# A change to a kernel

A Trainium2 kernel in Tile for eight cores. Each change is traced through the code before it is run; then its result is given, and at the end why.

## The inputs

From the reference program:

~~~python
kernel_name = 'mk_recurrent_d1_jaxref_r4_1e742a'
~~~

The reference program's inputs, by name, type and shape, before any split over the cores:

~~~text
L0_attn_hidden_states: bfloat16 [8, 512, 256]
L0_attn_Wq: bfloat16 [256, 256]
L0_attn_bq: bfloat16 [256]
L0_attn_Wk: bfloat16 [256, 256]
L0_attn_bk: bfloat16 [256]
L0_attn_Wv: bfloat16 [256, 256]
L0_attn_bv: bfloat16 [256]
L0_attn_dist_emb: bfloat16 [511, 16]
L0_attn_Wo: bfloat16 [256, 256]
L0_attn_bo: bfloat16 [256]
L0_attn_ln_gamma: bfloat16 [256]
L0_attn_ln_beta: bfloat16 [256]
L0_ffn_g1: bfloat16 [256]
L0_ffn_be1: bfloat16 [256]
L0_ffn_mix_w: bfloat16 [256, 256]
L0_ffn_mix_b: bfloat16 [256]
L0_ffn_g2: bfloat16 [256]
L0_ffn_be2: bfloat16 [256]
L0_ffn_router_w: bfloat16 [256, 8]
L0_ffn_w1: bfloat16 [8, 256, 1024]
L0_ffn_b1: bfloat16 [8, 1024]
L0_ffn_w2: bfloat16 [8, 1024, 256]
L0_ffn_b2: bfloat16 [8, 256]
~~~

## The kernel

This version passes the check below.

~~~python
import concourse.bass as bass
from concourse import mybir
BF = mybir.dt.bfloat16
F32 = mybir.dt.float32
ALU = mybir.AluOpType
ACT = mybir.ActivationFunctionType
PSUM = bass.MemoryType.PSUM
DRAM = bass.MemoryType.DRAM
S, E, H, D = 512, 256, 16, 16
NE, F = 8, 1024
TT = S // 128
NB, BS = 23, 64
NSLOT = 1536
I32 = mybir.dt.int32
PE = mybir.EngineType.PE
def input_shard_spec():
    return {"L0_attn_hidden_states": (("core_a", "core_b", "hbm"), None, None)}
def kernel(tc, ins, outs):
    nc = tc.nc
    out = outs[0]
    I = {k.replace("L0_attn_", "").replace("L0_ffn_", "f_"): v for k, v in ins.items()}
    ctx = []
    def pool(name, bufs=1, **kw):
        p = tc.tile_pool(name=name, bufs=bufs, **kw)
        v = p.__enter__()
        ctx.append(p)
        return v
    cst = pool("cst")
    wk = pool("wk", 2)
    att = pool("att")
    sm = pool("sm", 4)
    dr = pool("dr", space=DRAM)
    rt = pool("rt")
    up = pool("up", 2)
    qbp = pool("qbp", 2)
    tmp_cm = tc.tile_pool(name="tmp", bufs=1)
    tmp = tmp_cm.__enter__()
    x_sb = cst.tile([128, TT, E], BF, name="x_sb")
    for t in range(0, TT, 2):
        (nc.sync if t == 0 else nc.scalar).dma_start(out=x_sb[:, t:t + 2, :], in_=I["hidden_states"][0, 128 * t:128 * t + 256, :].rearrange("(t p) e -> p t e", p=128))
    ext = dr.tile([1040, 16], BF, name="ext")
    de = I["dist_emb"]
    nc.sync.dma_start(out=ext[256:767], in_=de[0:511])
    nc.sync.dma_start(out=ext[0:256], in_=de[255:511])
    nc.sync.dma_start(out=ext[767:1040], in_=de[510:511].to_broadcast([273, 16]))
    def load_w(nm, eng):
        t = cst.tile([128, 2, E], BF, name="w_" + nm)
        eng.dma_start(out=t[:], in_=I[nm].rearrange("(k p) e -> p k e", p=128))
        return t
    wkk = load_w("Wk", nc.scalar)
    wq = load_w("Wq", nc.scalar)
    b16, brow = {}, {}
    for nm in ("bk", "bq"):
        t = tmp.tile([16, 16], BF, name="b16" + nm)
        nc.sync.dma_start(out=t[:], in_=I[nm].rearrange("(h d) -> h d", d=16))
        b16[nm] = t
        t = tmp.tile([4, 2, 2, 32], BF, name="brow" + nm)
        for s in range(2):
            nc.sync.dma_start(out=t[:, s], in_=I[nm].rearrange("(u w c) -> w u c", u=2, c=32))
        brow[nm] = t
    L = tmp.tile([128, 8, 128], BF, name="L")
    v = ext[0:1024]
    nc.scalar.dma_start(out=L[:], in_=bass.AP(v.tensor, v.offset, [[16, 128], [2048, 8], [1, 128]]))
    wv = load_w("Wv", nc.sync)
    def load_bc(nm, eng):
        t = cst.tile([128, E], BF, name="bc_" + nm)
        eng.dma_start(out=t[:], in_=I[nm].rearrange("(o e) -> o e", o=1).to_broadcast([128, E]))
        return t
    bv = load_bc("bv", nc.sync)
    g1, be1 = [load_bc(n, nc.sync) for n in ("f_g1", "f_be1")]
    wmix = load_w("f_mix_w", nc.sync)
    mixb, g2, be2 = [load_bc(n, nc.sync) for n in ("f_mix_b", "f_g2", "f_be2")]
    rw = cst.tile([128, 2, NE], BF, name="rw")
    nc.sync.dma_start(out=rw[:], in_=I["f_router_w"].rearrange("(p k) e -> p k e", k=2))
    wo = load_w("Wo", nc.sync)
    bo, lng, lnb = [load_bc(n, nc.sync) for n in ("bo", "ln_gamma", "ln_beta")]
    b1n = cst.tile([NE, F], BF, name="b1n")
    nc.sync.dma_start(out=b1n[:], in_=I["f_b1"][:, :])
    b2n = cst.tile([NE, E], BF, name="b2n")
    nc.sync.dma_start(out=b2n[:], in_=I["f_b2"][:, :])
    w1 = cst.tile([128, NE, 2, F], BF, name="w1")
    w2 = cst.tile([128, NE, 8, E], BF, name="w2")
    for e in range(0, NE, 2):
        nc.sync.dma_start(out=w1[:, e:e + 2], in_=I["f_w1"][e:e + 2].rearrange("e (k p) f -> p e k f", p=128))
    for e in range(0, NE, 2):
        nc.sync.dma_start(out=w2[:, e:e + 2], in_=I["f_w2"][e:e + 2].rearrange("e (k p) d -> p e k d", p=128))
    ones = cst.tile([128, 128], BF, name="ones")
    nc.vector.memset(ones[:], 1.0)
    wz = {}
    for nm in ("bk", "bq"):
        z = tmp.tile([128, 2, H, 48], BF, name="wz" + nm)
        nc.vector.memset(z[:], 0.0)
        wz[nm] = z
    mhalf = cst.tile([128, 4], F32, name="mhalf")
    nc.vector.memset(mhalf[:], -0.5)
    ident = cst.tile([128, 128], BF, name="ident")
    nc.gpsimd.affine_select(out=ident[:], in_=ones[:], pattern=[[-1, 128]], compare_op=ALU.is_equal, fill=0.0, base=0, channel_multiplier=1)
    anti = tmp.tile([128, 128], BF, name="anti")
    nc.gpsimd.affine_select(out=anti[:], in_=ones[:], pattern=[[1, 128]], compare_op=ALU.is_equal, fill=0.0, base=-127, channel_multiplier=1)
    identf = cst.tile([128, 128], F32, name="identf")
    nc.vector.tensor_copy(identf[:], ident[:])
    onesx = tmp.tile([128, 8, 16], BF, name="onesx")
    nc.vector.memset(onesx[:], 1.0)
    def band(nm, step, base):
        m0 = tmp.tile([128, 8, 16], BF, name=nm + "0")
        nc.gpsimd.affine_select(out=m0[:], in_=onesx[:], pattern=[[step, 8], [0, 16]], compare_op=ALU.is_ge, fill=0.0, base=base, channel_multiplier=1)
        m1 = cst.tile([128, 8, 16], BF, name=nm)
        nc.gpsimd.affine_select(out=m1[:], in_=m0[:], pattern=[[-step, 8], [0, 16]], compare_op=ALU.is_ge, fill=0.0, base=15 - base, channel_multiplier=-1)
        return m1
    maskk = band("maskk", 16, -112)
    maskq = band("maskq", -16, 0)
    par = cst.tile([128, 2], F32, name="par")
    nc.vector.tensor_reduce(out=par[:], in_=maskq[:, :, 0].rearrange("p (a b) -> p b a", b=2), axis=mybir.AxisListType.X, op=ALU.add)
    psW = pool("psW", 2, space=PSUM)
    psS = pool("psS", 1, space=PSUM)
    psC = pool("psC", 1, space=PSUM)
    psM = pool("psM", 1, space=PSUM)
    def mbank():
        return psM.tile([128, 512], F32, name="psm")
    def wbank():
        return psW.tile([128, 512], F32, name="psw")
    def sbank(s):
        return psS.tile([128, 2, 64, 8], F32, name=f"sp{s}")
    def pow_mhalf(ap):
        nc.gpsimd.tensor_tensor(out=ap, in0=ap, in1=mhalf[:, 0:ap.shape[1]], op=ALU.pow)
    def stats(mv, src):
        st = sm.tile([128, 6], F32, name="st")
        nc.vector.bn_stats(out=st[:], in_=src)
        nc.vector.bn_aggr(out=mv, in_=st[:])
    def layernorm(dst, src, eps):
        mv = sm.tile([128, 2], F32, name="mv")
        stats(mv[:], src)
        rs = sm.tile([128, 1], F32, name="rs")
        nc.vector.tensor_scalar(out=rs[:], in0=mv[:, 1:2], scalar1=eps, scalar2=None, op0=ALU.add)
        pow_mhalf(rs[:])
        nc.vector.tensor_scalar(out=dst, in0=src, scalar1=mv[:, 0:1], scalar2=rs[:], op0=ALU.subtract, op1=ALU.mult)
    warm = mbank()
    for i in range(64):
        nc.tensor.matmul(warm[:, 0:128], lhsT=ones[:], rhs=ones[:], start=True, stop=True)
    acc = cst.tile([128, TT, E], F32, name="acc")
    sout = cst.tile([128, TT, E], F32, name="sout")
    xnb = tmp.tile([128, TT, E], BF, name="xnb")
    xnT = cst.tile([128, 2, S], BF, name="xnT")
    mv4 = cst.tile([128, TT, 2], F32, name="mv4")
    rs4 = cst.tile([128, TT], F32, name="rs4")
    for t in range(TT):
        stats(mv4[:, t, :], x_sb[:, t, :])
    nc.vector.tensor_scalar(out=rs4[:], in0=mv4[:, :, 1], scalar1=1e-5, scalar2=None, op0=ALU.add)
    pow_mhalf(rs4[:])
    for t in range(TT):
        nc.vector.tensor_scalar(out=xnb[:, t, :], in0=x_sb[:, t, :], scalar1=mv4[:, t, 0:1], scalar2=rs4[:, t:t + 1], op0=ALU.subtract, op1=ALU.mult)
    for k in range(2):
        ps = wbank()
        for t in range(TT):
            nc.tensor.matmul(ps[:, 128 * t:128 * t + 128], lhsT=xnb[:, t, 128 * k:128 * k + 128], rhs=ident[:], start=True, stop=True)
        nc.scalar.copy(xnT[:, k, :], ps[:])
    C, bias16, bcol = {}, {}, {}
    for nm, w in (("bk", wkk), ("bq", wq)):
        b16r = tmp.tile([16, 8, 16], BF, name="b16r" + nm)
        nc.vector.tensor_copy(b16r[:], b16[nm][:].unsqueeze(1).to_broadcast([16, 8, 16]))
        ps = mbank()
        nc.tensor.matmul(ps[:, 0:16], lhsT=b16r[:].rearrange("p i d -> p (i d)"), rhs=ident[0:16, 0:16], start=True, stop=True)
        nc.tensor.matmul(ps[:, 16:20], lhsT=brow[nm][:].rearrange("w s u c -> w (s u c)"), rhs=ident[0:4, 0:4], start=True, stop=True)
        t = tmp.tile([128, 20], F32, name="bias16" + nm)
        nc.vector.tensor_copy(t[:], ps[:, 0:20])
        bias16[nm] = t
    Qb, QB = {}, {}
    Kb = att.tile([128, 64, 8, 16], BF, name="Kb")
    for nm, w in (("bk", wkk), ("bq", wq)):
        for k in range(2):
            nc.vector.tensor_copy(wz[nm][:, k, :, 16:32], w[:, k].rearrange("p (h d) -> p h d", d=16))
    for nm in ("bk", "bq"):
        z = wz[nm]
        Cc = att.tile([128, 64, H], BF, name="C" + nm)
        for u in range(2):
            ps = sbank(u)
            pf = ps[:].rearrange("p u l h -> p (u l h)")
            for h in range(8):
                for k in range(2):
                    for j2 in range(2):
                        for g in range(4):
                            j = 2 * g + j2
                            if nm == "bk":
                                j = 7 - j
                            nc.tensor.matmul(pf[32 * g:32 * g + 32, 64 * h:64 * h + 64], lhsT=z[:, k, 8 * u + h, 16 - 16 * j2:48 - 16 * j2], rhs=xnT[:, k, j::8],
                                             start=(h == 0 and k == 0 and j2 == 0), stop=(h == 7 and k == 1 and j2 == 1), tile_position=(0, 32 * g))
            nc.vector.tensor_tensor(out=Cc[:, :, 8 * u:8 * u + 8], in0=pf[:, 0:512].rearrange("p (h a) -> p a h", a=64),
                                    in1=bias16[nm][:, 8 * u:8 * u + 8].unsqueeze(1).to_broadcast([128, 64, 8]), op=ALU.add)
        C[nm] = Cc
    def expand(nm, c, eng):
        Cc = C[nm]
        if nm == "bk":
            mask, dst = maskk, Kb[:, 16 * c:16 * c + 16]
        else:
            Qb[c] = qbp.tile([128, 16, 8, 16], BF, name="Qb")
            mask, dst = maskq, Qb[c][:]
        eng.tensor_tensor(out=dst,
                          in0=Cc[:, 16 * c:16 * c + 16].unsqueeze(2).to_broadcast([128, 16, 8, 16]),
                          in1=mask[:].unsqueeze(1).to_broadcast([128, 16, 8, 16]), op=ALU.mult)
    expand("bk", 0, nc.vector)
    expand("bq", 0, nc.vector)
    U = att.tile([128, 1024], BF, name="U")
    UR = att.tile([128, 1024], BF, name="UR")
    for T in range(0, 8, 2):
        ps = mbank()
        for q in range(2):
            nc.tensor.matmul(ps[:, 128 * q:128 * q + 128], lhsT=L[:, T + q, :], rhs=ident[:], start=True, stop=True)
            nc.tensor.matmul(ps[:, 384 - 128 * q:512 - 128 * q], lhsT=L[:, T + q, :], rhs=anti[:], start=True, stop=True)
        nc.scalar.copy(U[:, 128 * T:128 * T + 256], ps[:, 0:256])
        nc.scalar.copy(UR[:, 128 * (6 - T):128 * (6 - T) + 256], ps[:, 256:512])
    kT = att.tile([128, 4, S], BF, name="kT")
    pbias = cst.tile([128, 4, 2], F32, name="pbias")
    nc.vector.tensor_tensor(out=pbias[:], in0=bias16["bq"][:, 16:20].unsqueeze(2).to_broadcast([128, 4, 2]), in1=par[:].unsqueeze(1).to_broadcast([128, 4, 2]), op=ALU.mult)
    wp = {}
    for nm, w in (("bk", wkk), ("bq", wq)):
        p_ = cst.tile([128, 2, 4, 2, 2, 32], BF, name="wp" + nm)
        for k in range(2):
            for s in range(2):
                nc.gpsimd.tensor_copy(p_[:, k, :, s].rearrange("p w u c -> p u w c"), w[:, k].rearrange("p (u w c) -> p u w c", u=2, c=32))
        wp[nm] = p_
    for w in range(4):
        ps = wbank()
        for k in range(2):
            nc.tensor.matmul(ps[:], lhsT=wp["bk"][:, k, w].rearrange("p s u c -> p (s u c)"), rhs=xnT[:, k, :], start=(k == 0), stop=(k == 1))
        nc.scalar.activation(kT[:, w, :], ps[:], ACT.Identity, bias=bias16["bk"][:, 16 + w:17 + w], scale=1.0)
    def make_QB(a):
        QB[a] = qbp.tile([128, 4, 128, 2], BF, name="QB")
        ps = mbank()
        for w in range(4):
            for k in range(2):
                nc.tensor.matmul(ps[:, 128 * w:128 * w + 128], lhsT=wp["bq"][:, k, w].rearrange("p s u c -> p (s u c)"), rhs=xnT[:, k, 128 * a:128 * a + 128], start=(k == 0), stop=(k == 1))
        for e in range(2):
            nc.vector.scalar_tensor_tensor(out=QB[a][:, :, :, e], in0=ps[:].rearrange("p (w l) -> p w l", w=4), scalar=par[:, e:e + 1],
                                           in1=pbias[:, :, e:e + 1].to_broadcast([128, 4, 128]), op0=ALU.mult, op1=ALU.add)
    make_QB(0)
    V = att.tile([128, TT, H, 17], BF, name="V")
    nc.gpsimd.memset(V[:], 1.0)
    def make_v(t):
        ps = mbank()
        for k in range(2):
            nc.tensor.matmul(ps[:, 0:E], lhsT=xnT[:, k, 128 * t:128 * t + 128], rhs=wv[:, k, :], start=(k == 0), stop=(k == 1))
        nc.vector.tensor_tensor(out=V[:, t, :, 0:16], in0=ps[:, 0:E].rearrange("p (h d) -> p h d", d=16), in1=bv[:].rearrange("p (h d) -> p h d", d=16), op=ALU.add)
    for t in range(TT):
        nc.vector.tensor_scalar(out=acc[:, t, :], in0=x_sb[:, t, :], scalar1=mv4[:, t, 0:1], scalar2=rs4[:, t:t + 1], op0=ALU.subtract, op1=ALU.mult)
        nc.gpsimd.tensor_tensor(out=sout[:, t, :], in0=acc[:, t, :], in1=bo[:], op=ALU.add)
    n2b = cst.tile([128, TT, E], BF, name="n2b")
    comb = cst.tile([128, TT, NE], F32, name="comb")
    mka = cst.tile([128, TT, NE], F32, name="mka")
    rwf = cst.tile([128, 2, NE], F32, name="rwf")
    nc.gpsimd.tensor_copy(rwf[:], rw[:])
    rsn = cst.tile([128, TT], F32, name="rsn")
    nc.vector.tensor_tensor(out=rsn[:], in0=rs4[:], in1=rs4[:], op=ALU.mult)
    nc.vector.tensor_tensor(out=rsn[:], in0=rsn[:], in1=mv4[:, :, 1], op=ALU.mult)
    nc.vector.tensor_scalar(out=rsn[:], in0=rsn[:], scalar1=1e-5, scalar2=None, op0=ALU.add)
    pow_mhalf(rsn[:])
    def ffn_front(t):
        n1 = wk.tile([128, E], F32, name="n1")
        nc.vector.scalar_tensor_tensor(out=n1[:], in0=acc[:, t, :], scalar=rsn[:, t:t + 1], in1=g1[:], op0=ALU.mult, op1=ALU.mult)
        nc.vector.tensor_tensor(out=n1[:], in0=n1[:], in1=be1[:], op=ALU.add)
        n1b = wk.tile([128, E], BF, name="n1b")
        nc.vector.tensor_copy(n1b[:], n1[:])
        n1T = wk.tile([128, 2, 128], BF, name="n1T")
        ps = mbank()
        for k in range(2):
            nc.tensor.matmul(ps[:, 128 * k:128 * k + 128], lhsT=n1b[:, 128 * k:128 * k + 128], rhs=ident[:], start=True, stop=True)
        nc.vector.tensor_copy(n1T[:].rearrange("p k t -> p (k t)"), ps[:, 0:256])
        nc.gpsimd.tensor_tensor(out=n1[:], in0=n1[:], in1=acc[:, t, :], op=ALU.add)
        nc.gpsimd.tensor_tensor(out=n1[:], in0=n1[:], in1=mixb[:], op=ALU.add)
        ps = mbank()
        for k in range(2):
            nc.tensor.matmul(ps[:, 0:E], lhsT=n1T[:, k, :], rhs=wmix[:, k, :], start=(k == 0), stop=(k == 1))
        nc.vector.tensor_tensor(out=acc[:, t, :], in0=n1[:], in1=ps[:, 0:E], op=ALU.add)
        n2 = wk.tile([128, E], F32, name="n2")
        layernorm(n2[:], acc[:, t, :], 1e-5)
        nc.vector.tensor_tensor(out=n2[:], in0=n2[:], in1=g2[:], op=ALU.mult)
        nc.vector.tensor_tensor(out=n2[:], in0=n2[:], in1=be2[:], op=ALU.add)
        ps = mbank()
        for k in range(2):
            nc.tensor.matmul(ps[:, 128 * k:128 * k + 128], lhsT=n2[:, k::2], rhs=identf[:], start=True, stop=True)
        n2Tf = wk.tile([128, 2, 128], F32, name="n2Tf")
        nc.vector.tensor_copy(n2Tf[:].rearrange("p k t -> p (k t)"), ps[:, 0:256])
        nc.gpsimd.tensor_copy(n2b[:, t, :], n2[:])
        ps = mbank()
        for k in range(2):
            nc.tensor.matmul(ps[:, 0:NE], lhsT=n2Tf[:, k, :], rhs=rwf[:, k, :], start=(k == 0), stop=(k == 1))
        lg = sm.tile([128, NE], F32, name="lg")
        nc.vector.tensor_copy(lg[:], ps[:, 0:NE])
        m8 = sm.tile([128, 8], F32, name="m8")
        i8 = sm.tile([128, 8], mybir.dt.uint32, name="i8")
        nc.vector.max_with_indices(out_max=m8[:], out_indices=i8[:], in_=lg[:])
        i2 = sm.tile([128, 2], F32, name="i2")
        nc.vector.tensor_copy(i2[:], i8[:, 0:2])
        nm = sm.tile([128, 1], F32, name="nm")
        nc.vector.tensor_scalar(out=nm[:], in0=m8[:, 0:1], scalar1=-1.0, scalar2=None, op0=ALU.mult)
        ex = sm.tile([128, NE], F32, name="ex")
        sme = sm.tile([128, 1], F32, name="sme")
        nc.scalar.activation(ex[:], lg[:], ACT.Exp, bias=nm[:], scale=1.0, accum_out=sme[:])
        rse = sm.tile([128, 1], F32, name="rse")
        nc.vector.reciprocal(rse[:], sme[:])
        mk = sm.tile([128, NE], F32, name="mk")
        nc.vector.tensor_scalar(out=mk[:], in0=iota8[:], scalar1=i2[:, 0:1], scalar2=None, op0=ALU.is_equal)
        nc.vector.scalar_tensor_tensor(out=mka[:, t, :], in0=iota8[:], scalar=i2[:, 1:2], in1=mk[:], op0=ALU.is_equal, op1=ALU.add)
        nc.vector.scalar_tensor_tensor(out=comb[:, t, :], in0=ex[:], scalar=rse[:], in1=mka[:, t, :], op0=ALU.mult, op1=ALU.mult)
        cb = sm.tile([128, NE], BF, name="cb")
        nc.vector.tensor_copy(cb[:], comb[:, t, :])
        ps = mbank()
        nc.tensor.matmul(ps[0:NE, 0:128], lhsT=cb[:], rhs=ident[:], start=True, stop=True)
        cbT = sm.tile([NE, 128], BF, name="cbT")
        nc.vector.tensor_copy(cbT[:], ps[0:NE, 0:128])
        ps = mbank()
        nc.tensor.matmul(ps[:, 0:E], lhsT=cbT[:], rhs=b2n[:], start=True, stop=True)
        nc.vector.tensor_tensor(out=acc[:, t, :], in0=ps[:, 0:E], in1=acc[:, t, :], op=ALU.add)
    iot = cst.tile([128, 32], I32, name="iot")
    nc.gpsimd.iota(iot[:], pattern=[[1, 32]], base=0, channel_multiplier=0)
    iop = cst.tile([128, 1], I32, name="iop")
    nc.gpsimd.iota(iop[:], pattern=[[0, 1]], base=0, channel_multiplier=1)
    iotf = cst.tile([128, 32], F32, name="iotf")
    nc.gpsimd.tensor_copy(iotf[:], iot[:])
    iopf = cst.tile([128, 1], F32, name="iopf")
    nc.gpsimd.tensor_copy(iopf[:], iop[:])
    iota8 = iotf[:, 0:NE]
    iota64 = cst.tile([128, NE], F32, name="iota64")
    nc.gpsimd.tensor_scalar(out=iota64[:], in0=iota8, scalar1=float(BS), scalar2=None, op0=ALU.mult)
    tri = cst.tile([128, 128], BF, name="tri")
    nc.gpsimd.affine_select(out=tri[:], in_=ones[:], pattern=[[1, 128]], compare_op=ALU.is_ge, fill=0.0, base=-1, channel_multiplier=-1)
    ones8 = cst.tile([128, NE, NE], F32, name="ones8")
    nc.gpsimd.memset(ones8[:], 1.0)
    tri8 = cst.tile([128, NE, NE], F32, name="tri8")
    nc.gpsimd.affine_select(out=tri8[:], in_=ones8[:], pattern=[[1, NE], [-1, NE]], compare_op=ALU.is_ge, fill=0.0, base=0, channel_multiplier=0)
    zer = cst.tile([128, E], BF, name="zer")
    nc.gpsimd.memset(zer[:], 0.0)
    Xs = dr.tile([NSLOT, E], BF, name="Xs")
    nc.sync.dma_start(out=Xs[:, :].rearrange("(p c) e -> p c e", p=128), in_=zer[:].unsqueeze(1).to_broadcast([128, 12, E]))
    Ys = dr.tile([NSLOT, E], BF, name="Ys")
    idx = cst.tile([128, TT, 2], I32, name="idx")
    wgt = cst.tile([128, TT, 2], F32, name="wgt")
    ei = cst.tile([1, NB], I32, name="ei")
    b1g = cst.tile([128, 8, NB], F32, name="b1g")
    nT = cst.tile([128, 2, NSLOT], BF, name="nT")
    X = mybir.AxisListType.X
    def route():
        mb = rt.tile([128, TT, NE], BF, name="mb")
        nc.vector.tensor_copy(mb[:], mka[:])
        ps = mbank()
        first = True
        for t in range(TT):
            for u in range(t + 1):
                nc.tensor.matmul(ps[:, NE * t:NE * t + NE], lhsT=(tri if u == t else ones)[:], rhs=mb[:, u, :], start=first, stop=False)
                first = False
        for u in range(TT):
            nc.tensor.matmul(ps[:, 32:32 + NE], lhsT=ones[:], rhs=mb[:, u, :], start=False, stop=(u == TT - 1))
        pc = rt.tile([128, TT + 1, NE], F32, name="pc")
        nc.vector.tensor_copy(pc[:].rearrange("p t e -> p (t e)"), ps[:, 0:40])
        cmp = rt.tile([128, NE, NE], F32, name="cmp")
        nc.vector.tensor_tensor(out=cmp[:], in0=pc[:, TT, :].unsqueeze(2).to_broadcast([128, NE, NE]), in1=iota64[:].unsqueeze(1).to_broadcast([128, NE, NE]), op=ALU.is_gt)
        nb = rt.tile([128, NE], F32, name="nb")
        nc.vector.tensor_reduce(out=nb[:], in_=cmp[:], axis=X, op=ALU.add)
        nc.vector.tensor_tensor(out=cmp[:], in0=nb[:].unsqueeze(1).to_broadcast([128, NE, NE]), in1=tri8[:], op=ALU.mult)
        inc = rt.tile([128, NE], F32, name="inc")
        nc.vector.tensor_reduce(out=inc[:], in_=cmp[:], axis=X, op=ALU.add)
        exc = rt.tile([128, NE], F32, name="exc")
        nc.vector.tensor_tensor(out=exc[:], in0=inc[:], in1=nb[:], op=ALU.subtract)
        nc.vector.tensor_scalar(out=exc[:], in0=exc[:], scalar1=float(BS), scalar2=1.0, op0=ALU.mult, op1=ALU.add)
        val = rt.tile([128, TT, NE], F32, name="val")
        nc.vector.tensor_tensor(out=val[:], in0=pc[:, 0:TT, :], in1=exc[:].unsqueeze(1).to_broadcast([128, TT, NE]), op=ALU.add)
        nc.vector.tensor_tensor(out=val[:], in0=val[:], in1=mka[:], op=ALU.mult)
        v8 = rt.tile([128, TT, 8], F32, name="v8")
        for t in range(TT):
            nc.vector.max(out=v8[:, t, :], in_=val[:, t, :])
        nc.vector.tensor_scalar(out=idx[:], in0=v8[:, :, 0:2], scalar1=-1.0, scalar2=None, op0=ALU.add)
        prev = []
        for t in range(TT):
            for c in range(2):
                i = nc.gpsimd.indirect_dma_start(out=Xs[:, :], out_offset=bass.IndirectOffsetOnAxis(ap=idx[:, t, c:c + 1], axis=0), in_=n2b[:, t, :], in_offset=None)
                for p in prev:
                    tc.declare_no_dep(i.ins, p.ins, reason="unique rows")
                prev.append(i)
        cj = rt.tile([128, NB, NE], F32, name="cj")
        nc.vector.tensor_tensor(out=cj[:], in0=inc[:].unsqueeze(1).to_broadcast([128, NB, NE]), in1=iotf[:, 0:NB].unsqueeze(2).to_broadcast([128, NB, NE]), op=ALU.is_le)
        ej = rt.tile([128, NB], F32, name="ej")
        nc.vector.tensor_reduce(out=ej[:], in_=cj[:], axis=X, op=ALU.add)
        nc.vector.tensor_scalar(out=ej[:], in0=ej[:], scalar1=float(NE - 1), scalar2=None, op0=ALU.min)
        nc.vector.tensor_copy(ei[:], ej[0:1, :])
        oh = rt.tile([NE, NB], BF, name="oh")
        nc.vector.tensor_scalar(out=oh[:], in0=ej[0:NE, :], scalar1=iopf[0:NE, :], scalar2=None, op0=ALU.is_equal)
        ps = mbank()
        for ft in range(8):
            nc.tensor.matmul(ps[:, NB * ft:NB * ft + NB], lhsT=b1n[:, 128 * ft:128 * ft + 128], rhs=oh[:], start=True, stop=True)
        nc.vector.tensor_copy(b1g[:].rearrange("p f j -> p (f j)"), ps[:, 0:8 * NB])
        for c in range(2):
            nc.vector.tensor_tensor(out=cj[:, 0:TT], in0=val[:], in1=v8[:, :, c:c + 1].to_broadcast([128, TT, NE]), op=ALU.is_equal)
            nc.vector.scalar_tensor_tensor(out=cj[:, 0:TT], in0=cj[:, 0:TT], scalar=0.5, in1=comb[:], op0=ALU.mult, op1=ALU.mult)
            nc.vector.tensor_reduce(out=wgt[:, :, c], in_=cj[:, 0:TT], axis=X, op=ALU.add)
        for c in range(0, 12, 2):
            Xg = up.tile([128, 2, E], BF, name="Xg")
            nc.sync.dma_start(out=Xg[:], in_=Xs[128 * c:128 * c + 256, :].rearrange("(c p) e -> p c e", p=128))
            ps = mbank()
            for k in range(2):
                for q in range(2):
                    nc.tensor.matmul(ps[:, 256 * k + 128 * q:256 * k + 128 * q + 128], lhsT=Xg[:, q, 128 * k:128 * k + 128], rhs=ident[:], start=True, stop=True)
            nc.vector.tensor_copy(nT[:, :, 128 * c:128 * c + 256], ps[:].rearrange("p (k s) -> p k s", k=2))
    yTs = {}
    def moe_block(j):
        r = nc.values_load(ei[0:1, j:j + 1], engines=[PE], min_val=0, max_val=NE - 1)
        ps = mbank()
        w1f = w1[:].rearrange("p e k f -> p (e k f)")
        w2f = w2[:].rearrange("p e k d -> p (e k d)")
        for ft in range(8):
            for k in range(2):
                nc.tensor.matmul(ps[:, 64 * ft:64 * ft + 64], lhsT=w1f[:, bass.ds(r * 2048 + (1024 * k + 128 * ft), 128)], rhs=nT[:, k, BS * j:BS * j + BS], start=(k == 0), stop=(k == 1))
        u = up.tile([128, 8, BS], BF, name="u")
        nc.vector.tensor_tensor(out=u[:], in0=ps[:].rearrange("p (f s) -> p f s", f=8), in1=b1g[:, :, j:j + 1].to_broadcast([128, 8, BS]), op=ALU.add)
        th = up.tile([128, 8, BS], F32, name="th")
        nc.scalar.activation(th[:], u[:], ACT.Tanh, scale=0.5)
        hT = up.tile([128, 8, BS], BF, name="hT")
        nc.vector.scalar_tensor_tensor(out=hT[:], in0=th[:], scalar=1.0, in1=u[:], op0=ALU.add, op1=ALU.mult)
        py = wbank()
        for d in range(2):
            for ft in range(8):
                nc.tensor.matmul(py[:, 64 * d:64 * d + 64], lhsT=w2f[:, bass.ds(r * 2048 + (256 * ft + 128 * d), 128)], rhs=hT[:, ft, :], start=(ft == 0), stop=(ft == 7))
        if j % 2 == 0:
            yTs[0] = up.tile([128, 2, 2, BS], BF, name="yT")
        yT = yTs[0]
        nc.scalar.copy(yT[:, :, j % 2, :], py[:, 0:128].rearrange("p (d s) -> p d s", d=2))
        if j % 2 == 1 or j == NB - 1:
            n = 128 if j % 2 else 64
            pz = wbank()
            for d in range(2):
                nc.tensor.matmul(pz[0:n, 128 * d:128 * d + 128], lhsT=yT[:, d].rearrange("p b s -> p (b s)")[:, 0:n], rhs=ident[:], start=True, stop=True)
            ysb = up.tile([128, E], BF, name="ysb")
            nc.vector.tensor_copy(ysb[0:n, :], pz[0:n, 0:E])
            s0 = BS * (j - j % 2)
            nc.sync.dma_start(out=Ys[s0:s0 + n, :], in_=ysb[0:n, :])
    def moe_out():
        for t in range(TT):
            for c in range(2):
                yg = up.tile([128, E], BF, name="yg")
                nc.gpsimd.indirect_dma_start(out=yg[:], out_offset=None, in_=Ys[:, :], in_offset=bass.IndirectOffsetOnAxis(ap=idx[:, t, c:c + 1], axis=0))
                nc.vector.scalar_tensor_tensor(out=acc[:, t, :], in0=yg[:], scalar=wgt[:, t, c:c + 1], in1=acc[:, t, :], op0=ALU.mult, op1=ALU.add)
    tmp_cm.__exit__(None, None, None)
    rkp_cm = tc.tile_pool(name="rkp", bufs=3)
    rkp = rkp_cm.__enter__()
    pp_cm = tc.tile_pool(name="pp", bufs=2)
    pp = pp_cm.__enter__()
    units = [(a, b) for a in range(4) for b in range(4)]
    RKs, Ps, cpss = {}, {}, {}
    def w_bank(n, rq):
        if n >= len(units):
            return
        a, b = units[n]
        if rq == 0:
            RKs[n] = rkp.tile([128, H, 128], BF, name="RK")
        ps = wbank()
        for q in range(4):
            rb = 16 * b + rq * 4 + q
            j0 = 128 * a - 8 * rb + 504
            nc.tensor.matmul(ps[:, 128 * q:128 * q + 128], lhsT=U[:, j0:j0 + 128], rhs=Kb[:, rb].rearrange("p j h -> p (j h)"), start=True, stop=True)
        dst = RKs[n][:, :, 32 * rq:32 * rq + 32]
        src = ps[:].rearrange("p (r h) -> p h r", h=H)
        if rq == 3:
            nc.scalar.copy(dst, src)
        else:
            nc.vector.tensor_copy(dst, src)
    def qk(n, sp):
        a, b = units[n]
        for w in range(4):
            for g in range(4):
                s, u = divmod(g, 2)
                nc.tensor.matmul(sp[s][:, u, :, 2 * w:2 * w + 2], lhsT=kT[32 * g:32 * g + 32, w, 128 * b:128 * b + 128],
                                 rhs=QB[a][32 * g:32 * g + 32, w, 64 * s:64 * s + 64, :], start=(w == 0), stop=False, tile_position=(32 * g, 0))
    def rel_q(n, s, sp):
        a, b = units[n]
        for lb in range(8):
            l0 = 128 * a + 64 * s + 8 * lb
            m0 = 512 - l0 + 128 * b
            for u in range(2):
                nc.tensor.matmul(sp[s][:, u, 8 * lb:8 * lb + 8, :], lhsT=UR[:, m0:m0 + 128], rhs=Qb[a][:, 8 * s + lb, :, 8 * u:8 * u + 8], start=False, stop=False)
    def rel_k(n, s, sp):
        RK = RKs[n]
        for u in range(2):
            for h in range(8):
                nc.tensor.matmul(sp[s][:, u, :, h], lhsT=RK[:, 8 * u + h, :], rhs=ident[:, 64 * s:64 * s + 64], start=False, stop=(h == 7))
        if s == 0:
            Ps[n] = pp.tile([128, H, 128], BF, name="P")
        nc.scalar.activation(Ps[n][:, :, 64 * s:64 * s + 64].rearrange("p (u h) l -> p u h l", u=2), sp[s][:].rearrange("p u l h -> p u h l"), ACT.Exp, scale=0.25)
    def ctx_mm(n):
        a, b = units[n]
        if b == 0:
            cpss[a] = psC.tile([128, 512], F32, name="cps")
        for h in range(H):
            nc.tensor.matmul(cpss[a][:, 17 * h:17 * h + 17], lhsT=Ps[n][:, h, :], rhs=V[:, b, h, :], start=(b == 0 and h == 0), stop=(b == 3 and h == H - 1))
    def attn_out(a):
        c3 = cpss[a][:, 0:272].rearrange("p (h c) -> p h c", c=17)
        rc = sm.tile([128, H], F32, name="rc")
        nc.vector.reciprocal(rc[:], c3[:, :, 16])
        cn = wk.tile([128, H, 16], BF, name="cn")
        nc.vector.tensor_tensor(out=cn[:], in0=c3[:, :, 0:16], in1=rc[:].unsqueeze(2).to_broadcast([128, H, 16]), op=ALU.mult)
        attn_tail(a, cn)
    def attn_tail(a, cn):
        cf = cn[:].rearrange("p h d -> p (h d)")
        ps = mbank()
        for k in range(2):
            nc.tensor.matmul(ps[:, 128 * k:128 * k + 128], lhsT=cf[:, 128 * k:128 * k + 128], rhs=ident[:], start=True, stop=True)
        cT = wk.tile([128, 2, 128], BF, name="cT")
        nc.vector.tensor_copy(cT[:].rearrange("p k t -> p (k t)"), ps[:, 0:256])
        ps = mbank()
        for k in range(2):
            nc.tensor.matmul(ps[:, 0:E], lhsT=cT[:, k, :], rhs=wo[:, k, :], start=(k == 0), stop=(k == 1))
        so = sout[:, a, :]
        nc.vector.tensor_tensor(out=so, in0=so, in1=ps[:, 0:E], op=ALU.add)
        layernorm(so, so, 1e-12)
        nc.vector.tensor_tensor(out=so, in0=so, in1=lng[:], op=ALU.mult)
        nc.vector.tensor_tensor(out=so, in0=so, in1=lnb[:], op=ALU.add)
    for rq in range(4):
        w_bank(0, rq)
    expand("bk", 1, nc.vector)
    for rq in range(4):
        w_bank(1, rq)
    for n in range(len(units)):
        sp = [sbank(0), sbank(1)]
        qk(n, sp)
        if n < 2:
            expand("bk", n + 2, nc.vector)
        if n % 4 == 1 and n < 12:
            expand("bq", n // 4 + 1, nc.gpsimd)
            make_QB(n // 4 + 1)
        w_bank(n + 2, 0)
        rel_q(n, 0, sp)
        if n < 4:
            make_v(n)
        w_bank(n + 2, 1)
        rel_k(n, 0, sp)
        if n > 0:
            ctx_mm(n - 1)
            if n % 4 == 0:
                attn_out(n // 4 - 1)
        w_bank(n + 2, 2)
        rel_q(n, 1, sp)
        if 1 <= n < 5:
            ffn_front(n - 1)
        if n == 5:
            route()
        w_bank(n + 2, 3)
        rel_k(n, 1, sp)
    ctx_mm(len(units) - 1)
    attn_out(3)
    for j in range(NB):
        moe_block(j)
    moe_out()
    pp_cm.__exit__(None, None, None)
    rkp_cm.__exit__(None, None, None)
    fin = pool("fin")
    mine = fin.tile([128, TT, E], BF, name="mine")
    every = fin.tile([128, 8, TT * E], BF, name="every")
    for t in range(TT):
        g = wk.tile([128, E], F32, name="g")
        nc.scalar.activation(g[:], acc[:, t, :], ACT.Tanh, scale=0.5)
        nc.vector.scalar_tensor_tensor(out=g[:], in0=g[:], scalar=1.0, in1=acc[:, t, :], op0=ALU.add, op1=ALU.mult)
        nc.vector.scalar_tensor_tensor(out=g[:], in0=g[:], scalar=0.5, in1=sout[:, t, :], op0=ALU.mult, op1=ALU.mult)
        nc.vector.tensor_tensor(out=mine[:, t, :], in0=g[:], in1=x_sb[:, t, :], op=ALU.add)
    with tc.collective(replica_groups=[list(range(8))], shared_outs=[every[:]], sems=1) as cc:
        (recv,) = cc.sems
        cc.remote_dma_broadcast_einops(every[:], mine[:].rearrange("p t e -> p (t e)"), remote_sem=recv, repeat="R p f -> S p R f")
        cc.wait_inc(recv, 16, acquire=[every[:]])
    for t in range(TT):
        nc.sync.dma_start(out=out[:, 128 * t:128 * t + 128, :].rearrange("r p e -> p r e"), in_=every[:, :, E * t:E * t + E])
    for p in reversed(ctx):
        p.__exit__(None, None, None)
~~~

## The check

Each version is built for the chip and then run in the instruction-level simulator with its race detector on. The run must end, and the outputs must be finite and agree with the reference within bounds. A version can fail by a data race, a semaphore race, a deadlock, NaN or inf, wrong values, a read of memory that it has not written, or a refusal by the build. The simulator fills memory that was never written with NaN and refuses most reads of bytes that still belong to an earlier tile. Tile gives a tile its slot at its first write; tiles of one tag take their slots in the order in which the code first writes them, while other ready work may be reordered; a deadlock over slots is found when the kernel is built.

## Change 1, to the kernel above

~~~diff
--- before.py
+++ after.py
@@ -54,9 +54,8 @@
         t = tmp.tile([16, 16], BF, name="b16" + nm)
         nc.sync.dma_start(out=t[:], in_=I[nm].rearrange("(h d) -> h d", d=16))
         b16[nm] = t
-        t = tmp.tile([4, 2, 2, 32], BF, name="brow" + nm)
-        for s in range(2):
-            nc.sync.dma_start(out=t[:, s], in_=I[nm].rearrange("(u w c) -> w u c", u=2, c=32))
+        t = tmp.tile([2, 128], BF, name="brow" + nm)
+        nc.sync.dma_start(out=t[:], in_=I[nm].rearrange("(u c) -> u c", u=2))
         brow[nm] = t
     L = tmp.tile([128, 8, 128], BF, name="L")
     v = ext[0:1024]
@@ -109,8 +108,6 @@
         return m1
     maskk = band("maskk", 16, -112)
     maskq = band("maskq", -16, 0)
-    par = cst.tile([128, 2], F32, name="par")
-    nc.vector.tensor_reduce(out=par[:], in_=maskq[:, :, 0].rearrange("p (a b) -> p b a", b=2), axis=mybir.AxisListType.X, op=ALU.add)
     psW = pool("psW", 2, space=PSUM)
     psS = pool("psS", 1, space=PSUM)
     psC = pool("psC", 1, space=PSUM)
@@ -160,9 +157,9 @@
         nc.vector.tensor_copy(b16r[:], b16[nm][:].unsqueeze(1).to_broadcast([16, 8, 16]))
         ps = mbank()
         nc.tensor.matmul(ps[:, 0:16], lhsT=b16r[:].rearrange("p i d -> p (i d)"), rhs=ident[0:16, 0:16], start=True, stop=True)
-        nc.tensor.matmul(ps[:, 16:20], lhsT=brow[nm][:].rearrange("w s u c -> w (s u c)"), rhs=ident[0:4, 0:4], start=True, stop=True)
-        t = tmp.tile([128, 20], F32, name="bias16" + nm)
-        nc.vector.tensor_copy(t[:], ps[:, 0:20])
+        nc.tensor.matmul(ps[:, 16:18], lhsT=brow[nm][:], rhs=ident[0:2, 0:2], start=True, stop=True)
+        t = cst.tile([128, 18], F32, name="bias16" + nm)
+        nc.vector.tensor_copy(t[:], ps[:, 0:18])
         bias16[nm] = t
     Qb, QB = {}, {}
     Kb = att.tile([128, 64, 8, 16], BF, name="Kb")
@@ -208,30 +205,22 @@
             nc.tensor.matmul(ps[:, 384 - 128 * q:512 - 128 * q], lhsT=L[:, T + q, :], rhs=anti[:], start=True, stop=True)
         nc.scalar.copy(U[:, 128 * T:128 * T + 256], ps[:, 0:256])
         nc.scalar.copy(UR[:, 128 * (6 - T):128 * (6 - T) + 256], ps[:, 256:512])
-    kT = att.tile([128, 4, S], BF, name="kT")
-    pbias = cst.tile([128, 4, 2], F32, name="pbias")
-    nc.vector.tensor_tensor(out=pbias[:], in0=bias16["bq"][:, 16:20].unsqueeze(2).to_broadcast([128, 4, 2]), in1=par[:].unsqueeze(1).to_broadcast([128, 4, 2]), op=ALU.mult)
-    wp = {}
-    for nm, w in (("bk", wkk), ("bq", wq)):
-        p_ = cst.tile([128, 2, 4, 2, 2, 32], BF, name="wp" + nm)
-        for k in range(2):
-            for s in range(2):
-                nc.gpsimd.tensor_copy(p_[:, k, :, s].rearrange("p w u c -> p u w c"), w[:, k].rearrange("p (u w c) -> p u w c", u=2, c=32))
-        wp[nm] = p_
-    for w in range(4):
+    kT = att.tile([128, 2, S], BF, name="kT")
+    for u in range(2):
         ps = wbank()
         for k in range(2):
-            nc.tensor.matmul(ps[:], lhsT=wp["bk"][:, k, w].rearrange("p s u c -> p (s u c)"), rhs=xnT[:, k, :], start=(k == 0), stop=(k == 1))
-        nc.scalar.activation(kT[:, w, :], ps[:], ACT.Identity, bias=bias16["bk"][:, 16 + w:17 + w], scale=1.0)
+            nc.tensor.matmul(ps[:], lhsT=wkk[:, k, 128 * u:128 * u + 128], rhs=xnT[:, k, :], start=(k == 0), stop=(k == 1))
+        nc.scalar.activation(kT[:, u, :], ps[:], ACT.Identity, bias=bias16["bk"][:, 16 + u:17 + u], scale=1.0)
     def make_QB(a):
-        QB[a] = qbp.tile([128, 4, 128, 2], BF, name="QB")
-        ps = mbank()
-        for w in range(4):
+        QB[a] = qbp.tile([128, 2, 128, 8], BF, name="QB")
+        ps = mbank()
+        qs = wk.tile([128, 2, 128], BF, name="qs")
+        for u in range(2):
             for k in range(2):
-                nc.tensor.matmul(ps[:, 128 * w:128 * w + 128], lhsT=wp["bq"][:, k, w].rearrange("p s u c -> p (s u c)"), rhs=xnT[:, k, 128 * a:128 * a + 128], start=(k == 0), stop=(k == 1))
-        for e in range(2):
-            nc.vector.scalar_tensor_tensor(out=QB[a][:, :, :, e], in0=ps[:].rearrange("p (w l) -> p w l", w=4), scalar=par[:, e:e + 1],
-                                           in1=pbias[:, :, e:e + 1].to_broadcast([128, 4, 128]), op0=ALU.mult, op1=ALU.add)
+                nc.tensor.matmul(ps[:, 128 * u:128 * u + 128], lhsT=wq[:, k, 128 * u:128 * u + 128], rhs=xnT[:, k, 128 * a:128 * a + 128], start=(k == 0), stop=(k == 1))
+        nc.vector.tensor_tensor(out=qs[:], in0=ps[:, 0:256].rearrange("p (u l) -> p u l", u=2), in1=bias16["bq"][:, 16:18].unsqueeze(2).to_broadcast([128, 2, 128]), op=ALU.add)
+        for u in range(2):
+            nc.vector.tensor_tensor(out=QB[a][:, u], in0=qs[:, u].unsqueeze(2).to_broadcast([128, 128, 8]), in1=maskq[:, :, 0].unsqueeze(1).to_broadcast([128, 128, 8]), op=ALU.mult)
     make_QB(0)
     V = att.tile([128, TT, H, 17], BF, name="V")
     nc.gpsimd.memset(V[:], 1.0)
@@ -399,12 +388,13 @@
                 for q in range(2):
                     nc.tensor.matmul(ps[:, 256 * k + 128 * q:256 * k + 128 * q + 128], lhsT=Xg[:, q, 128 * k:128 * k + 128], rhs=ident[:], start=True, stop=True)
             nc.vector.tensor_copy(nT[:, :, 128 * c:128 * c + 256], ps[:].rearrange("p (k s) -> p k s", k=2))
-    yTs = {}
-    def moe_block(j):
+    yTs, regs, hTs = {}, {}, {}
+    w1f = w1[:].rearrange("p e k f -> p (e k f)")
+    w2f = w2[:].rearrange("p e k d -> p (e k d)")
+    def moe_a(j):
         r = nc.values_load(ei[0:1, j:j + 1], engines=[PE], min_val=0, max_val=NE - 1)
-        ps = mbank()
-        w1f = w1[:].rearrange("p e k f -> p (e k f)")
-        w2f = w2[:].rearrange("p e k d -> p (e k d)")
+        regs[j] = r
+        ps = mbank()
         for ft in range(8):
             for k in range(2):
                 nc.tensor.matmul(ps[:, 64 * ft:64 * ft + 64], lhsT=w1f[:, bass.ds(r * 2048 + (1024 * k + 128 * ft), 128)], rhs=nT[:, k, BS * j:BS * j + BS], start=(k == 0), stop=(k == 1))
@@ -412,25 +402,34 @@
         nc.vector.tensor_tensor(out=u[:], in0=ps[:].rearrange("p (f s) -> p f s", f=8), in1=b1g[:, :, j:j + 1].to_broadcast([128, 8, BS]), op=ALU.add)
         th = up.tile([128, 8, BS], F32, name="th")
         nc.scalar.activation(th[:], u[:], ACT.Tanh, scale=0.5)
-        hT = up.tile([128, 8, BS], BF, name="hT")
-        nc.vector.scalar_tensor_tensor(out=hT[:], in0=th[:], scalar=1.0, in1=u[:], op0=ALU.add, op1=ALU.mult)
+        hTs[j] = up.tile([128, 8, BS], BF, name="hT")
+        nc.vector.scalar_tensor_tensor(out=hTs[j][:], in0=th[:], scalar=1.0, in1=u[:], op0=ALU.add, op1=ALU.mult)
+    def moe_b(j):
+        r, hT = regs[j], hTs[j]
         py = wbank()
         for d in range(2):
             for ft in range(8):
                 nc.tensor.matmul(py[:, 64 * d:64 * d + 64], lhsT=w2f[:, bass.ds(r * 2048 + (256 * ft + 128 * d), 128)], rhs=hT[:, ft, :], start=(ft == 0), stop=(ft == 7))
         if j % 2 == 0:
             yTs[0] = up.tile([128, 2, 2, BS], BF, name="yT")
-        yT = yTs[0]
-        nc.scalar.copy(yT[:, :, j % 2, :], py[:, 0:128].rearrange("p (d s) -> p d s", d=2))
+        nc.scalar.copy(yTs[0][:, :, j % 2, :], py[:, 0:128].rearrange("p (d s) -> p d s", d=2))
         if j % 2 == 1 or j == NB - 1:
-            n = 128 if j % 2 else 64
-            pz = wbank()
-            for d in range(2):
-                nc.tensor.matmul(pz[0:n, 128 * d:128 * d + 128], lhsT=yT[:, d].rearrange("p b s -> p (b s)")[:, 0:n], rhs=ident[:], start=True, stop=True)
-            ysb = up.tile([128, E], BF, name="ysb")
-            nc.vector.tensor_copy(ysb[0:n, :], pz[0:n, 0:E])
-            s0 = BS * (j - j % 2)
-            nc.sync.dma_start(out=Ys[s0:s0 + n, :], in_=ysb[0:n, :])
+            moe_c(j - j % 2, 128 if j % 2 else 64, yTs[0])
+    def moe_c(j, n, yT):
+        pz = wbank()
+        for d in range(2):
+            nc.tensor.matmul(pz[0:n, 128 * d:128 * d + 128], lhsT=yT[:, d].rearrange("p b s -> p (b s)")[:, 0:n], rhs=ident[:], start=True, stop=True)
+        ysb = up.tile([128, E], BF, name="ysb")
+        nc.vector.tensor_copy(ysb[0:n, :], pz[0:n, 0:E])
+        nc.sync.dma_start(out=Ys[BS * j:BS * j + n, :], in_=ysb[0:n, :])
+    moe_steps = [lambda: moe_a(0)]
+    for j_ in range(NB):
+        if j_ + 1 < NB:
+            moe_steps.append(lambda j=j_ + 1: moe_a(j))
+        moe_steps.append(lambda j=j_: moe_b(j))
+    def moe(k):
+        for _ in range(min(k, len(moe_steps))):
+            moe_steps.pop(0)()
     def moe_out():
         for t in range(TT):
             for c in range(2):
@@ -461,13 +460,11 @@
             nc.scalar.copy(dst, src)
         else:
             nc.vector.tensor_copy(dst, src)
-    def qk(n, sp):
+    def qk(n, s, sp):
         a, b = units[n]
-        for w in range(4):
-            for g in range(4):
-                s, u = divmod(g, 2)
-                nc.tensor.matmul(sp[s][:, u, :, 2 * w:2 * w + 2], lhsT=kT[32 * g:32 * g + 32, w, 128 * b:128 * b + 128],
-                                 rhs=QB[a][32 * g:32 * g + 32, w, 64 * s:64 * s + 64, :], start=(w == 0), stop=False, tile_position=(32 * g, 0))
+        for u in range(2):
+            nc.tensor.matmul(sp[s][:, u].rearrange("p l h -> p (l h)"), lhsT=kT[:, u, 128 * b:128 * b + 128],
+                             rhs=QB[a][:, u, 64 * s:64 * s + 64, :].rearrange("p l h -> p (l h)"), start=True, stop=False)
     def rel_q(n, s, sp):
         a, b = units[n]
         for lb in range(8):
@@ -518,34 +515,32 @@
         w_bank(1, rq)
     for n in range(len(units)):
         sp = [sbank(0), sbank(1)]
-        qk(n, sp)
+        m = 3 if n >= 7 else 0
+        for s in range(2):
+            qk(n, s, sp)
+            rel_q(n, s, sp)
+            w_bank(n + 2, 2 * s)
+            if n < 4 and s == 0:
+                make_v(n)
+            rel_k(n, s, sp)
+            moe(m)
+            w_bank(n + 2, 2 * s + 1)
+            if s == 0 and n > 0:
+                ctx_mm(n - 1)
+                if n % 4 == 0:
+                    attn_out(n // 4 - 1)
         if n < 2:
             expand("bk", n + 2, nc.vector)
         if n % 4 == 1 and n < 12:
-            expand("bq", n // 4 + 1, nc.gpsimd)
+            expand("bq", n // 4 + 1, nc.vector)
             make_QB(n // 4 + 1)
-        w_bank(n + 2, 0)
-        rel_q(n, 0, sp)
         if n < 4:
-            make_v(n)
-        w_bank(n + 2, 1)
-        rel_k(n, 0, sp)
-        if n > 0:
-            ctx_mm(n - 1)
-            if n % 4 == 0:
-                attn_out(n // 4 - 1)
-        w_bank(n + 2, 2)
-        rel_q(n, 1, sp)
-        if 1 <= n < 5:
-            ffn_front(n - 1)
-        if n == 5:
+            ffn_front(n)
+        if n == 4:
             route()
-        w_bank(n + 2, 3)
-        rel_k(n, 1, sp)
+    moe(len(moe_steps))
     ctx_mm(len(units) - 1)
     attn_out(3)
-    for j in range(NB):
-        moe_block(j)
     moe_out()
     pp_cm.__exit__(None, None, None)
     rkp_cm.__exit__(None, None, None)
~~~

### Trace

1. Hunks in order.
 - `brow` becomes `[2, 128]` from one DMA.
 - `par` is removed.
 - `bias16` becomes `[128, 18]` and moves from `tmp` to `cst`.
 - `wp` and `pbias` are removed; `kT` becomes `[128, 2, S]`.
 - `QB` becomes `[128, 2, 128, 8]`, with a new `wk` tile `qs`.
 - `moe_block` is split into `moe_a`, `moe_b` and `moe_c`, driven by `moe_steps` (tags `psm`, `psw`, `hT`, `yT`, `ysb`).
 - `qk` takes `s` and uses the full 128 rows.
 - The unit loop is reordered: `qk`, `rel_q`, `w_bank`, `rel_k`, `moe`, `w_bank` run per `s`. Both `expand` calls, `make_QB`, `ffn_front` and `route` go to the end of the iteration.

2. `brow`. The DMA views the 256 biases as `(u c) -> u c` with u=2, so c=128, which fills all of `[2, 128]`. The matmul has K=2, M=128 and N=2 and writes `ps[:, 16:18]`; the copy takes `ps[:, 0:18]`, and columns 0 to 15 come from the first matmul. Does the second `start=True` in the same bank spoil columns 0 to 15? The Trainium skill's PSUM page says that `first_mm` clears bits and not data, and each group is a single matmul, so both results stand.

3. Lifetime of `bias16`. `make_QB(1)` to `make_QB(3)` run after `tmp_cm.__exit__`, and they now read `bias16["bq"][:, 16:18]`. The new line `t = cst.tile([128, 18], F32, ...)` keeps those bytes out of the released pool. Each `nm` has its own tag in `cst`.

4. `kT`. For u=0, `wkk[:, k, 0:128]` has M=128 with N=512, one bank, and the two k trips accumulate. Row p of `kT[:, u]` is head 8u + p//16, component p%16. The bias column 16+u holds bias 128u+p in row p, which matches.

5. `QB`. `band("maskq", -16, 0)` keeps p - 16j >= 0 and 16j - p + 15 >= 0, hence j = p//16. `maskq[:, :, 0]` is `[128, 8]`, broadcast over 128 positions. `QB[p, u, l, h]` is then q for head 8u+h where p//16 == h, and zero elsewhere. Contraction over 128 rows gives the score of that head. `qs` is written whole (2x128) before both reads. Both operands of the second `tensor_tensor` are in SBUF and start at partition 0.

6. `qk`. `sp[s][:, u]` is 64x8 = 512 fp32, exactly one bank of a two-bank tile. For s=0 and s=1, each u opens its bank with `start=True`; `rel_q` and `rel_k` follow with `start=False`, and the last `rel_k` for h=7 ends the group. No other group opens in that bank between them. The row-tile positions are gone, so no two row tiles meet in one bank.

7. Space. `QB` grows by 2048 B in each of two slots (4096), and `qs` adds 2x512. The two `wp` tiles (2x2048) go, and `kT` shrinks by 2048. The sum falls, so there is no suspicion there.

8. The reordered loop: does every `w_bank` still find its `Kb` rows written? `w_bank` reads `Kb[:, rb]` with `rb = 16 * b + rq * 4 + q`. The writer is `expand("bk", c, ...)`, with `dst = Kb[:, 16 * c:16 * c + 16]`.
 Before the loop the order is `expand("bk", 0)`, then `w_bank(0, 0..3)` reading rows 0..15, then `expand("bk", 1)`, then `w_bank(1, 0..3)` reading rows 16..31. All of these are covered.
 At n=0, s=0 come `qk`, `rel_q`, then `w_bank(n + 2, 2 * s)`, that is `w_bank(2, 0)`. `units[2]` is (0, 2), so b=2 and rb = 32, 33, 34, 35. The only writer of rows 32..47 is `expand("bk", 2)`, which is `expand("bk", n + 2, nc.vector)` under `if n < 2`. In the new code that stands after the whole `for s in range(2)` loop.
 `w_bank(2, 1)`, `w_bank(2, 2)` and `w_bank(2, 3)` (rows 36..47) also come before it. In the old code the expand stood before `w_bank(n + 2, 0)`.

9. Can the scheduler rescue this order? Dependencies follow the traced order: the matmul read comes first, and the later `expand` becomes a write after that read, so it must wait for the matmul. No schedule puts the write first.
 Could another tile have filled those bytes? `Kb` is the only tile of its tag in `att`, a pool that is not released, and only `expand` writes it. The bytes of rows 32..47 are therefore untouched and hold the NaN fill. At n=1 the same happens with `w_bank(3, 0..3)`, which reads rows 48..63 ahead of `expand("bk", 3)`.

10. Consequence. `nc.tensor.matmul(..., rhs=Kb[:, rb]...)` takes never-written rows, `RKs[2]` is copied from that PSUM bank, and at n=2 `rel_k` would bring it into `sp[s]` and the exponentials. From n=4 on the rows are written, so units (1, 2) and later are sound; units 2 and 3 are not.

11. The remaining moves. `expand("bq", n // 4 + 1)` and `make_QB` at the end of n=1 serve n=4; those at n=5 serve n=8 and at n=9 serve n=12. With two slots, at n=5 `Qb[2]` takes the slot of `Qb[0]`, last read at n=3. `make_v(n)` precedes `ctx_mm(n)`, which runs in iteration n+1. `RK` has three slots for n, n+1 and n+2. `P` has two, and P[n-1] is still live when P[n] starts. `ffn_front(0..3)` precedes `route()` at n=4.

12. MoE steps. There are 1 + 22 + 23 = 46, and from n=7 six run per iteration, 54 in nine iterations, so all are spent before the final `moe(len(moe_steps))`. The order is a0, a1, b0, a2, b1: at a2 the third `hT` needs the slot of hT[0], whose reader b0 has already been issued. With j=22, `moe_b(22)` calls `moe_c(22, 64, yT)`, which reads `yT[...][:, 0:64]`; only that half was written, by the copy with j % 2 == 0. `moe_a` uses `psm` and `moe_b` uses `psw`, each consumed before the next tile of the tag needs it.

13. Weighing. One fault stands, certain on every schedule: `w_bank(2, 0)` in the first unit iteration reads `Kb[:, 32:36]` before `expand("bk", 2)` has written it. It is met at that matmul, ahead of any output. NaN on the way (E) is the nearest rival name for the same event, since the bytes hold the NaN fill; the cause and the first occurrence is the read of never-written memory. The forecast is a failure by that read.

Verdict before the run: it reads memory that it has not written, or goes out of bounds (chance of passing: 2 in 100).

### Result

The version read memory that it had not written, or went out of bounds.

~~~text
concourse.bass_interp.WorkerFailure: Worker process crashed during simulation: 1 (exit code 1), 2 (exit code 1), 3 (exit code 1), 4 (exit code 1), 5 (exit code 1), 6 (exit code 1), 7 (exit code 1), 8 (exit code 1)
Worker 1 raised RuntimeError: Attempt to read data for sbuf tensor Kb_332 (id: 57) accessed memory that's uninitialized
(The other workers' errors are in this exception's `raised`, and on stderr.)
~~~

## Trying a fix

Step 8 found this. The message's tensor Kb_332 (id: 57) is the tile `Kb`; workers 1 to 8 run the same code. `w_bank(2, 0)` reads rows 32 to 35 before `expand("bk", 2)`. The repair puts that expansion ahead of the `s` loop, covering unit 3 too.

~~~diff
--- before.py
+++ after.py
@@ -516,4 +516,6 @@
     for n in range(len(units)):
         sp = [sbank(0), sbank(1)]
+        if n < 2:
+            expand("bk", n + 2, nc.vector)
         m = 3 if n >= 7 else 0
         for s in range(2):
@@ -530,6 +532,4 @@
                 if n % 4 == 0:
                     attn_out(n // 4 - 1)
-        if n < 2:
-            expand("bk", n + 2, nc.vector)
         if n % 4 == 1 and n < 12:
             expand("bq", n // 4 + 1, nc.vector)
~~~

Rows 32 to 47 are now written in unit 0 and rows 48 to 63 in unit 1, each before its first `w_bank`, so the matmul waits for the write. No tile is added and `C["bk"]` stays in `att`. `Qb` and `QB` for the next four units are still made at n = 1, 5 and 9. What remains is a fault hidden behind the first, most likely in the interleaved MoE steps, where two expert registers are live at once; their slot order looks sound. Chance of passing: 90 in 100.

The patched version passed the check.

The pass confirms that writing rows 32 to 63 of `Kb` ahead of the `s` loop removes the failing read. The check met no second fault in the MoE steps behind it; the patched version was not run on a chip. The patch cures the fault. It gives up only the late place of `expand("bk", n + 2)`, and keeps the rest of the change.

## Why change 1 failed

The rule that decides the case is that a read needs a write earlier in the code: a write traced later waits for the read and cannot supply it. The message shows the first half, the read of bytes not yet written. Before the change, the call `expand("bk", n + 2, nc.vector)` stood ahead of `w_bank(n + 2, 0)`, which protected these lines.

Hardware would compute wrong values too (inferred from the code, not run): units 2 and 3 would build `RK` from whatever SBUF held.

The trace in hindsight. The forecast of a failure was right. Steps 8 and 9 decided it, and both hold: the first compared the rows written with the rows read, and the second ruled out a rescue by the scheduler.

Recounted: 46 MoE steps against room for 54 pops from n=7; two `QB` slots growing by 2048 B each.

The failing run settles the `Kb` read. The patched version, which keeps the new `qk`, `QB`, `bias16` and MoE split, supports steps 2 to 7, 11 and 12 in the simulator. No step rested on left-out lines. The trace named no second fault, and none showed.

To carry over. When a loop body is reordered and a producer call moves, run the first trips by hand: list the index ranges already written, and compare them with the index range that each look-ahead call such as `w_bank(n + 2, ...)` reads.
